# Masked cross-attention followed by a top-1 routed mixture of experts

A Trainium2 kernel in raw Bass, and a series of changes to it. Each change is traced through the code, then its result is given.

Five engine streams are written out by hand in one block and ordered only by semaphores; `W` emits a wait when the engine has not already waited for that count. The main loop of `NS` = 256 steps runs the attention: the tensor engine does projections, scores and transposes, the scalar engine exponentials and PSUM copies, the vector engine maxima, splits and routing, and the gpsimd engine normalises the exponentials and scatters each routed row into 128-row tiles of `XS`, one expert per tile. A second pipeline then runs up to `NT` = 96 tiles: sync loads a tile into the `TXR` ring, the vector engine normalises it, the tensor engine transposes it and does two matmuls around the scalar engine's `Relu`, the vector engine adds the residual into `TY`, and the gpsimd engine scatters `TY` to `out`. The flag `EF` chooses between overlapping the first 24 tiles with the end of the attention (`usual`, `side_by_side`) and running them after it (`general`, `one_by_one`). Most tile rings lie in `STG`, over the weight staging pieces that the attention has finished with.

## The inputs

The reference program's inputs, by name, type and shape:

~~~text
x: float32 [32, 256, 256]
ctx_1024: float32 [32, 256, 256]
mask_BxS2_bf0: bool [32, 256]
L0_xattn_Wq: float32 [256, 1024]
L0_xattn_Wk: float32 [256, 1024]
L0_xattn_Wv: float32 [256, 1024]
L0_xattn_Wo: float32 [1024, 256]
L0_xattn_bo: float32 [256]
L0_ffn_router_w: float32 [32, 256]
L0_ffn_router_b: float32 [32]
L0_ffn_weights1: float32 [32, 256, 64]
L0_ffn_bias1: float32 [32, 64]
L0_ffn_weights2: float32 [32, 64, 256]
L0_ffn_bias2: float32 [32, 256]
~~~

## The kernel

This version passes the check below. Parts that the changes do not touch are left out, as marked.

~~~python
import numpy as np
import concourse.bass as bass
import concourse.mybir as mybir
from contextlib import ExitStack
F32 = mybir.dt.float32
F32R = mybir.dt.float32r
BF16 = mybir.dt.bfloat16
I32 = mybir.dt.int32
U32 = mybir.dt.uint32
U8 = mybir.dt.uint8
ALU = mybir.AluOpType
ACT = mybir.ActivationFunctionType
AX = mybir.AxisListType
NB = 32
NS = 256
NE = 32
NT = 96
ROW = 260
FMAX = float(np.finfo(np.float32).max)
EARLY = 24
SURE = 64
STEP = 4
MASKED = FMAX / 2
LT = 2
LP = 3
LO = 4
NX, NY = 20, 8
LY = 6
PIECES = ["q0", "k0", "v0", "q1", "k1", "v1", "q2", "k2", "v2", "v3", "q3", "k3", "o0", "o1", "o2", "o3"]
FIRST = 5
LATER = {0: [5, 6], 1: [7, 8], 2: [9, 10], 3: [11, 12], 4: [13], 6: [14], 8: [15]}
V0 = [(0, 0, -1, "ML"), (1, 0, -1, "OL"), (0, 1, 2, "OL"), (1, 1, 2, "OR"), (0, 2, 3, "OL"), (1, 2, 3, "OR"),
      (0, 3, 4, "MR"), (1, 3, 5, "MR")]
PE_ORDER = ["s0 s1 q k p v o"] * 8
ACT_ORDER = ["o v x y c w e0 e1 q t0 t1"] * 8
DVE_ORDER = ["o r m0 s m1 s m2 s c m3 s a s l s l q0 s l q1 s l q2 s l q3 s l"] * 8
POOL_ORDER = ["P0 P1 n0 n1", "A n0 n1", "B K n0 n1", "C n0 n1", "M n0 n1", "n0 n1", "R0 R1 R2 n0 n1", "X0 X1 X2 n0 n1"]
def split_by(name):
    return PIECES.index(name) + 1
def ev_router(b):
    return 8 * (b + 2) + 2 - LP if b < NB - 1 else NS + 2
def ev_rank(b):
    return min(8 * (b + 2) + 4 - LP, NS + 1) if b < NB - 1 else NS + 3
def xattn_moe(nc, ctxT, x, mask, wp, bo, rwT, rb, w1, b1T, w2a, kf, ki, out):
    es = ExitStack()
    sems = {}
    def sem(name):
        if name not in sems:
            sems[name] = es.enter_context(nc.semaphore(name))
        return sems[name]
    def sb(name, shape, d=F32):
        return es.enter_context(nc.sbuf_tensor(name, shape, d))
    XS = nc.dram_tensor("xs_tiles", (NT * 128, ROW), F32, kind="Internal").ap()
    UD = nc.dram_tensor("u_rows", (NB, 256), F32, kind="Internal").ap()
    with es:
        with nc.sbuf_tensor("WQKV", [128, 6, 2, 1024], F32R) as WQKV:
            Wqh, Wql, Wkh, Wkl, Wvh, Wvl = (WQKV[:, k, :, :] for k in range(6))
        W2 = sb("W2", [128, 8192])
        W1 = sb("W1", [128, 4096])
        Woh, Wol = sb("Woh", [128, 8, 256], F32R), sb("Wol", [128, 8, 256], F32R)
        STG = sb("STG", [128, 16, 512])
        B1 = sb("B1", [64, NE])
        RW = sb("RW", [128, 2, NE])
        RB = sb("RB", [128, 2 * NE])
        BO = sb("BO", [128, 256])
        KF = sb("KF", [128, 672])
        KI = sb("KI", [128, 64], I32)
        IDN, CMK, IOE = KF[:, 0:128], KF[:, 128:512], KF[:, 512:544]
        LTM, ON = sb("LTM", [128, 128], BF16), sb("ON", [128, 128], BF16)
        MHALF = sb("MHALF", [128, 2])
        CT = [sb(f"CT{k}", [128, 2, 256]) for k in range(2)]
        X = [sb(f"X{k}", [128, 2, 256]) for k in range(2)]
        XN = sb("XN", [128, 2, 256])
# ... lines 74 to 80 left out
        VV = sb("VV", [128, 4096])
        V = [VV[:, 2048 * k:2048 * k + 2048].rearrange("p (n c) -> p n c", n=2) for k in range(2)]
        MU = [sb(f"MU{k}", [128, 256], U8) for k in range(2)]
        KB = sb("KB", [128, 256])
        MB = [sb(f"MB{k}", [128, 384]) for k in range(2)]
        UB = sb("UB", [128, 256])
        XB = [sb(f"XB{k}", [128, 2, 256]) for k in range(2)]
        DA = [sb(f"DA{k}", [128, 2]) for k in range(2)]
        XR = [sb(f"XR{k}", [128, 2, ROW]) for k in range(2)]
        X2 = sb("X2", [128, 2, 256])
        X2T = sb("X2T", [128, 2, 256])
        ZR = sb("ZR", [128, ROW])
        QKA = [sb(f"QKA{k}", [128, 512], F32R) for k in range(2)]
        QKB = [sb(f"QKB{k}", [128, 512], F32R) for k in range(2)]
        KLA = [sb(f"KLA{k}", [128, 256], F32R) for k in range(2)]
        KLB = [sb(f"KLB{k}", [128, 256], F32R) for k in range(2)]
        QK = (QKA, QKB)
        KL = (KLA, KLB)
        P = [sb(f"P{k}", [128, 2, 384]) for k in range(3)]
        PT = [sb(f"PT{k}", [128, 2, 384]) for k in range(3)]
        BI = [sb(f"BI{k}", [128, 4]) for k in range(3)]
        SU = [sb(f"SU{k}", [128, 4]) for k in range(3)]
        RC = [sb(f"RC{k}", [128, 4]) for k in range(3)]
        OTh = [sb(f"OTh{k}", [128, 256], F32R) for k in range(2)]
        OTl = [sb(f"OTl{k}", [128, 256], F32R) for k in range(2)]
        LG = sb("LG", [128, 2, NE])
        M8 = sb("M8", [128, 2, 8])
        I8 = sb("I8", [128, 2, 8], U32)
        IXF = sb("IXF", [128, 2])
        OHB = sb("OHB", [128, 2, NE], BF16)
        CU = [sb(f"CU{k}", [128, NE], BF16) for k in range(2)]
        RK = sb("RK", [128, 96])
        CAP, OFF1, END = (sb(n, [128, NE]) for n in ("CAP", "OFF1", "END"))
        ra, rb_ = sb("ra", [128, NE + 1]), sb("rb_", [128, NE + 1])
        rg = [sb(f"rg{k}", [128, NE + 1]) for k in range(2)]
        rd, rf, rm = (sb(f"r{k}", [128, NE]) for k in range(3))
        SEL, SLR, SLM = (sb(n, [128, 2, NE]) for n in ("SEL", "SLR", "SLM"))
        SLF = sb("SLF", [128, 2])
        SLI = [sb(f"SLI{k}", [128, 2], I32) for k in range(2)]
        MF = sb("MF", [1, NB], U8)
        MFm = sb("MFm", [1, 1])
        FLG = sb("FLG", [1, 1], I32)
        EI = sb("EI", [1, NT], I32)
        LOW = sb("LOW", [1, 2])
        EF, CNT = sb("EF", [1, 1], I32), sb("CNT", [1, 1], I32)
        ps = [es.enter_context(nc.psum_tensor(f"ps{k}", [128, 512], F32)) for k in range(8)]
        SBK, TBK = ps[0:2], ps[2:4]
        PVB, QKK, OUTB, MI = ps[4], ps[5], ps[6], ps[7]
        def v0_place(i):
            m, h = V0[i][3]
            return (MI if m == "M" else OUTB)[:, (0 if h == "L" else 256):(256 if h == "L" else 512)]
        def x_bank(g):
            return OUTB if g == 1 else MI
        def piece(i):
            w, j = PIECES[i][0], int(PIECES[i][1])
            if w == "o":
                d = [m[:, 2 * j:2 * j + 2, :] for m in (Woh, Wol)]
            else:
                d = [m[:, :, 256 * j:256 * j + 256] for m in {"q": (Wqh, Wql), "k": (Wkh, Wkl), "v": (Wvh, Wvl)}[w]]
            return STG[:, i, :].rearrange("p (a b) -> p a b", a=2), d[0], d[1]
        def rings():
            flat, at = STG[:, :, :].rearrange("p a b -> p (a b)"), 0
            for n, size in ((12, ROW), (5, 128), (3, 256), (4, 256), (4, 128), (NY, 256)):
                yield [flat[:, at + size * k:at + size * (k + 1)] for k in range(n)]
                at += n * size
        TXR, TW1, TX2, TXT, THT, TY = rings()
        TXR += [VV[:, ROW * k:ROW * k + ROW] for k in range(NX - 12)]
        waited = {}
        def W(e, name, val):
            key = (id(e), name)
            if val > 0 and waited.get(key, 0) < val:
                waited[key] = val
                e.wait_ge(sem(name), val)
        def chain(e, first=None):
            last = [first]
            def link(name, counts, fn, alone=False):
                if last[0] is not None and not alone:
                    W(e, *last[0])
                fn().then_inc(sem(name), 1)
                counts[name] = counts.get(name, 0) + 1
                last[0] = (name, counts[name])
            return link
        def fork(e, reg, general, usual, counts=None):
            w0, c0 = dict(waited), dict(counts or {})
            with e.If(reg > 0):
                general()
            w1, c1 = dict(waited), dict(counts or {})
            for d, d0 in ((waited, w0), (counts, c0)):
                if d is not None:
                    d.clear()
                    d.update(d0)
            with e.Else():
                usual()
            assert c1 == (counts or {})
            for k in list(waited):
                waited[k] = min(waited[k], w1.get(k, 0))
        def blocks(e, count, it, lag):
            def more(k):
                if k < NT:
                    w0 = dict(waited)
                    with e.If(count > k):
                        for j in range(k, k + STEP):
                            it(j, NT)
                        more(k + STEP)
                    waited.clear()
                    waited.update(w0)
                    with e.Else():
                        finish(k)
                else:
                    finish(k)
            def finish(k):
                for j in range(k, k + lag):
                    it(j, k)
            more(SURE)
        def side_by_side(tail, it):
            for k in range(EARLY):
                for f in tail.get(k, []):
                    f()
                it(k, NT)
        def one_by_one(tail, it):
            for k in sorted(tail):
                for f in tail[k]:
                    f()
            for k in range(EARLY):
                it(k, NT)
        def lazily(f, b, count):
            got = []
            def item(k):
                if not got:
                    got.extend(f(b))
                got[k]()
            return [lambda k=k: item(k) for k in range(count)]
        def h_place(m):
            q = 64 * (m % 2) if m >= EARLY else 0
            return ps[2 + m // 2 % 2][q:q + 64, (128 * (m % 2) if m < EARLY else 0):][:, 0:128]
        QI = ((0, 256), (256, 384))
        with nc.Block() as block:
            @block.sync
            def _(e):
                def load_x(b):
                    W(e, "g_xb", b - 1)
                    e.dma_start(X[b % 2][:, :, :], x[b].rearrange("(n p) c -> p n c", p=128)).then_inc(sem(f"l_x{b % 2}"), 16)
                def load_c(b):
                    W(e, "v_c", b - 1)
                    e.dma_start(CT[b % 2][:, :, :], ctxT[b].rearrange("(k p) t -> p k t", p=128)).then_inc(sem(f"l_c{b % 2}"), 16)
                def load_m(b):
                    W(e, "g_kb", b - 1)
                    e.dma_start(MU[b % 2][:, :], mask[b].partition_broadcast(128)).then_inc(sem(f"l_m{b % 2}"), 16)
                def load_u(b):
                    W(e, "g_xb", b)
                    e.dma_start(UB[:, :], UD[b].partition_broadcast(128)).then_inc(sem("l_ub"), 16)
                def load_w(*which):
                    for i in which:
                        e.dma_start(STG[:, i, :], wp[i]).then_inc(sem(f"l_w{i}"), 16)
                load_x(0)
                e.dma_start(IDN, kf[:, 0:128]).then_inc(sem("l_id"), 16)
                e.dma_start(MF[:, :], mask[:, 0:1].rearrange("b o -> o b"), allow_slow_non_contiguous=True).then_inc(sem("l_mf"), 16)
                load_w(0, 1)
                load_c(0)
# ... lines 240 to 268 left out
                for t in range(NS):
# ... lines 270 to 272 left out
                    if t == 5:
                        e.dma_start(RW[:, :, :], rwT).then_inc(sem("l_r"), 16)
                        for n in range(2):
                            e.dma_start(RB[:, NE * n:NE * n + NE], rb.partition_broadcast(128)).then_inc(sem("l_r"), 16)
                        e.dma_start(KI[:, :], ki).then_inc(sem("l_r"), 16)
                    if p == 1 and b + 2 < NB:
# ... lines 279 to 284 left out
                    if 6 <= t < 22:
                        e.dma_start(XS.rearrange("(n p) c -> p n c", p=128)[:, 6 * t - 36:6 * t - 30, :],
                                    ZR[:, :].unsqueeze(1).to_broadcast([128, 6, ROW])).then_inc(sem("l_pre"), 16)
                    if t == NS - 8:
                        W(e, "p_v", 8 * (NB - 1))
                        e.dma_start(W1[:, :], w1).then_inc(sem("l_e1"), 16)
                        e.dma_start(B1[:, :], b1T).then_inc(sem("l_e1"), 16)
                    if t == NS - 2:
                        W(e, "p_qk", NS)
                        e.dma_start(W2[0:65, :], w2a).then_inc(sem("l_e2"), 16)
                def load_e(a, z):
                    e.dma_start(EI[:, a:z], XS.bitcast(I32).rearrange("(n p) c -> p n c", p=128)[0:1, a:z, 259:260]
                                .rearrange("p n c -> p (n c)"), allow_slow_non_contiguous=True).then_inc(sem("l_ei1" if a else "l_ei0"), 16)
                def packed(b):
                    for k in range(2):
                        W(e, f"g_sc{k}", 32 * ((b - k) // 2 + 1))
                def tile(k, n):
                    if k < n:
                        if k >= 12:
                            W(e, "p_pv", NS)
                        if k >= NX:
                            W(e, f"g_o{(k - NX) % NY}", 16 * ((k - NX) // NY + 1))
                        e.dma_start(TXR[k % NX], XS[k * 128:(k + 1) * 128, :]).then_inc(sem(f"l_t{k % NX}"), 16)
                    else:
                        for q in range(NY):
                            W(e, f"g_o{q}", 16 * len(range(q, n, NY)))
                def usual():
                    packed(NB - 3)
                    load_e(0, EARLY)
                    for k in range(EARLY):
                        tile(k, NT)
                    packed(NB - 1)
                    load_e(EARLY, NT)
                def general():
                    packed(NB - 1)
                    load_e(0, EARLY)
                    load_e(EARLY, NT)
                    for k in range(EARLY):
                        tile(k, NT)
                W(e, "v_ef", 1)
                fork(e, e.value_load(EF[0:1, 0:1]), general, usual)
                for k in range(EARLY, SURE):
                    tile(k, NT)
                W(e, "v_cnt", 1)
                blocks(e, e.value_load(CNT[0:1, 0:1]), tile, 1)
            @block.tensor
            def _(e):
                def mm(out_, l, r, start, stop=False):
                    return e.matmul(out_, l, r, start=start, stop=stop, skip_group_check=True)
                def mm3(out_, lh, ll, rh, rl, start, stop):
                    mm(out_, lh, rh, start)
                    mm(out_, lh, rl, False)
                    return mm(out_, ll, rh, False, stop)
# ... lines 338 to 382 left out
                def qk(t):
                    proj(t, 0)
                    proj(t, 1)
# ... lines 386 to 413 left out
                def outp(u):
                    b, p = u // 8, u % 8
                    W(e, "v_o", u + 1)
                    if b == 0:
                        W(e, "v_w", split_by(f"o{p // 2}"))
                        W(e, "a_v0", 6)
                    if p == 0:
                        W(e, "v_x1", b)
                    for n in range(2):
                        i = mm3(OUTB[:, 256 * n:256 * n + 256], OTh[u % 2][:, 128 * n:128 * n + 128],
                                OTl[u % 2][:, 128 * n:128 * n + 128], Woh[:, p, :], Wol[:, p, :], p == 0 and n == 0, p == 7)
                    i.then_inc(sem("p_o"), 1)
                def two(dst, src, k):
                    for n in range(2):
                        i = e.transpose(dst[:, 256 + 128 * n:384 + 128 * n], src[:, n, 128 * k:128 * k + 128], IDN)
                    return i
                def tx(g):
                    b, k = g // 2, g % 2
                    W(e, "g_xn", b + 1)
                    two(x_bank(g), XN, k).then_inc(sem("p_x"), 1)
                def tx2(g):
                    b, k = g // 2, g % 2
                    W(e, "g_x2", b + 1)
                    two(MI, X2, k).then_inc(sem("p_x2"), 1)
                def vtile(dst, b, n, q):
                    W(e, "v_c", b + 1)
# ... lines 440 to 452 left out
                def misc(t):
# ... lines 454 to 468 left out
                    if b + 1 < NB:
                        vtile(MI[:, 0:256], b + 1, p // 4, p % 4).then_inc(sem("p_v"), 1)
                W(e, "l_id", 16)
                tx(0)
# ... lines 473 to 520 left out
                def tx2_last(k):
                    W(e, "a_v", 8 * (NB - 1))
                    W(e, "a_x2", 2 * NB - 2)
                    W(e, "v_n2", 1)
                    for n in range(2):
                        i = e.transpose(MI[:, 256 * k + 128 * n:256 * k + 128 * n + 128], X2[:, n, 128 * k:128 * k + 128], IDN)
                    i.then_inc(sem("p_x2"), 1)
                def last_router():
                    W(e, "v_rk", NB - 1)
                    router(NB - 1).then_inc(sem("p_pv"), 1)
                def last_rank(b):
                    W(e, "v_o", NS)
                    W(e, "v_lg", b + 1)
                    rank(b).then_inc(sem("p_pv"), 1)
                def last_pv():
                    W(e, "v_lg", NB - 1)
                    pv(NS - 1).then_inc(sem("p_pv"), 1)
                def tail():
                    return {0: [last_pv, lambda: outp(NS - 2)], 1: [lambda: outp(NS - 1), lambda: last_rank(NB - 2)],
                            4: [lambda: tx2_last(0), lambda: tx2_last(1)], 5: [last_router], 7: [lambda: last_rank(NB - 1)]}
                def tile(k, n):
                    m = k - 4
                    if 0 <= m < n:
                        W(e, "l_ei0" if m < EARLY else "l_ei1", 16)
                        ex = e.value_load(EI[0:1, m:m + 1], min_val=0, max_val=NE - 1)
                    if k < n:
                        W(e, "a_e", 4 * NS)
                        W(e, "v_tx", k + 1)
                        W(e, "a_tx", k - 1)
                        for j in range(2):
                            i = e.transpose(ps[k % 2][:, 128 * j:128 * j + 128], TX2[k % 3][:, 128 * j:128 * j + 128], IDN)
                        i.then_inc(sem("p_tx"), 1)
                    if k % 2 == 0 and 2 <= k <= n:
                        W(e, "a_t0", NS)
                        W(e, "a_t1", NS)
                        W(e, "a_tx", k)
                        W(e, "v_tw", k)
                        W(e, "a_h", k - 4)
                        pair = [(q, j) for q in (k - 2, k - 1) for j in range(2)]
                        for q, j in pair if k <= EARLY else sorted(pair, key=lambda v: v[1]):
                            i = mm(h_place(q), TW1[q % 5][:, 64 * j:64 * j + 64], TXT[q % 4][:, 128 * j:128 * j + 128], j == 0, j == 1)
                        i.then_inc(sem("p_h"), 1)
                    if 0 <= m < n:
                        W(e, "v_q", NS)
                        W(e, "v_x1", NB)
                        W(e, "l_e2", 16)
                        W(e, "a_h", m + 1)
                        W(e, "g_one", 1)
                        W(e, "v_y", m - 2)
                        W(e, "a_x2", 2 * NB if m == 2 else 0)
                        mm(ps[5 + m % 3][:, 0:256], THT[m % 4][0:65, :], W2[0:65, bass.ds(ex * 256, 256)], True, True).then_inc(sem("p_y"), 1)
                W(e, "v_ef", 1)
                fork(e, e.value_load(EF[0:1, 0:1]), lambda: one_by_one(tail(), tile), lambda: side_by_side(tail(), tile))
                for k in range(EARLY, SURE):
                    tile(k, NT)
                W(e, "v_cnt", 1)
                blocks(e, e.value_load(CNT[0:1, 0:1]), tile, 4)
            @block.scalar
            def _(e):
                def exps(t, h):
                    for it in range(2):
                        a, z = QI[it]
                        c = 2 * h + it
                        W(e, "v_m", 4 * t + 2 * h + 2)
                        W(e, "p_t", 2 * (t - 3) + h + 1)
                        e.activation(P[t % 3][:, h, a:z], SBK[h][:, a:z], ACT.Exp, bias=BI[t % 3][:, c:c + 1], scale=-1.0,
                                     accum_out=SU[t % 3][:, c:c + 1]).then_inc(sem("a_e"), 1)
                def ev_t(u, h):
                    W(e, "p_t", 2 * u + h + 1)
                    W(e, "p_pv", u - 2)
                    e.copy(PT[u % 3][:, h, :], TBK[h][:, 0:384]).then_inc(sem(f"a_t{h}"), 1)
                def ev_q(t):
                    W(e, "p_qk", t + 1)
                    e.copy(QKA[t % 2][0:64, :], QKK[0:64, :]).then_inc(sem("a_q"), 1)
                    e.copy(QKB[t % 2][64:128, :], QKK[64:128, :]).then_inc(sem("a_q"), 1)
                def ev_o(u):
                    W(e, "p_pv", u + 1)
                    W(e, "p_o", u - 1)
                    e.copy(OTh[u % 2][:, :], PVB[:, 0:256]).then_inc(sem("a_o"), 1)
                def ev_x(g):
                    b, k = g // 2, g % 2
                    W(e, "p_x", g + 1)
                    e.copy(xTh[b % 2][:, k, :], x_bank(g)[:, 256:512]).then_inc(sem("a_x"), 1)
# ... lines 604 to 614 left out
                def ev_x2(g):
                    W(e, "p_x2", g + 1)
                    e.copy(X2T[:, g % 2, :], MI[:, 256:512]).then_inc(sem("a_x2"), 1)
                def ev_v0(t):
                    for i, (n, q, step, where) in enumerate(V0):
# ... lines 620 to 622 left out
                def hi_w(i):
                    w, h, l = piece(i)
                    W(e, f"l_w{i}", 16)
                    e.copy(h, w).then_inc(sem("a_w"), 1)
# ... lines 627 to 636 left out
                ev_q(1)
                ev_c(1)
                for t in range(NS + 2):
                    b, p = t // 8, t % 8
                    g = t - 1
                    for w in ACT_ORDER[p].split():
                        if w in "vxy":
                            W(e, "p_v", min(t, 8 * (NB - 1)))
                        if w == "o" and 0 <= t - LP - 1 < NS:
                            ev_o(t - LP - 1)
                        if w == "v" and 0 <= g < 8 * (NB - 1):
                            ev_v(g)
                            ev_v0(g)
                        if w == "x" and 0 <= g < 8 * (NB - 1) and g % 8 in (1, 2):
# ... lines 651 to 661 left out
                            exps(t, int(w[1]))
                        if w == "q" and t + 2 < NS:
                            ev_q(t + 2)
                        if w[0] == "t" and 0 <= t - LT < NS:
                            ev_t(t - LT, int(w[1]))
                def x2_last(k):
                    W(e, "p_x2", 2 * NB)
                    e.copy(X2T[:, k, :], MI[:, 256 * k:256 * k + 256]).then_inc(sem("a_x2"), 1)
                def tail():
                    return {0: [lambda: ev_o(NS - 2)], 1: [lambda: ev_o(NS - 1)], 4: [lambda: x2_last(0), lambda: x2_last(1)]}
                def tile(k, n):
                    h = k % 2 == 0 and 2 <= k <= n
                    if h:
                        W(e, "l_ei0" if k <= EARLY else "l_ei1", 16)
                        ex = [e.value_load(EI[0:1, m:m + 1], min_val=0, max_val=NE - 1) for m in (k - 2, k - 1)]
                    if k < n:
                        W(e, "p_tx", k + 1)
                        W(e, "p_h", (k - 4) // 2 + 1)
                        e.copy(TXT[k % 4], ps[k % 2][:, 0:256]).then_inc(sem("a_tx"), 1)
                    if h:
                        W(e, "l_e1", 32)
                        W(e, "p_h", k // 2)
                        for x_, m in zip(ex, (k - 2, k - 1)):
                            W(e, "p_y", m - 3)
                            e.activation(THT[m % 4][0:64, :], h_place(m), ACT.Relu,
                                         bias=B1[:, bass.ds(x_, 1)]).then_inc(sem("a_h"), 1)
                W(e, "v_ef", 1)
                fork(e, e.value_load(EF[0:1, 0:1]), lambda: one_by_one(tail(), tile), lambda: side_by_side(tail(), tile))
                for k in range(EARLY, SURE):
                    tile(k, NT)
                W(e, "v_cnt", 1)
                blocks(e, e.value_load(CNT[0:1, 0:1]), tile, 1)
            @block.vector
            def _(e):
                n_ = {}
                def maxes(t, h):
                    for it in range(2):
                        a, z = QI[it]
                        c = 2 * h + it
                        def f(a=a, z=z, c=c):
# ... lines 702 to 704 left out
                            e.tensor_tensor_reduce(out=SBK[h][:, a:z], in0=SBK[h][:, a:z], in1=MB[t // 8 % 2][:, a:z],
                                                   scale=-0.125, scalar=FMAX, op0=ALU.add, op1=ALU.min,
                                                   accum_out=BI[t % 3][:, c:c + 1]).then_inc(sem("v_m"), 1)
                        yield f
# ... lines 709 to 715 left out
                def recip(t):
                    W(e, "a_e", 4 * t + 4)
                    e.reciprocal(RC[t % 3][:, :], SU[t % 3][:, :]).then_inc(sem("v_r"), 1)
                def lo_q(t):
                    k = t % 2
                    A, B = slice(0, 64), slice(64, 128)
                    def sub(dst, rows, c, h):
                        W(e, "a_q", 2 * t + h + 1)
                        return e.tensor_tensor(dst, QKK[rows, c:c + 256], QK[h][k][rows, c:c + 256].bitcast(F32), ALU.subtract)
# ... lines 725 to 743 left out
                def stats(c, src, st, mv):
                    return [lambda n=n: c("v_l", n_, lambda: e.bn_stats(st[:, n, :], src(n)), alone=n > 0) for n in range(2)] + \
                           [lambda n=n: c("v_l", n_, lambda: e.bn_aggr(mv(n), st[:, n, :]), alone=n > 0) for n in range(2)]
# ... lines 747 to 750 left out
                def x1(b, n):
                    W(e, "p_o", 8 * b + 8)
                    W(e, "g_xb", b + 1)
                    W(e, f"g_sc{b % 2}", 32 * (b // 2))
                    if n == 0:
                        W(e, "v_da", b + 1)
                    i = e.scalar_tensor_tensor(out=XR[b % 2][:, n, 0:256], in0=OUTB[:, 256 * n:256 * n + 256],
                                               scalar=DA[b % 2][:, 1:2] if n == 0 else 1.0, in1=XB[b % 2][:, n, :],
                                               op0=ALU.mult, op1=ALU.add)
                    if n == 1:
                        i.then_inc(sem("v_x1"), 1)
                def ln2a(b):
                    c = chain(e, ("v_x1", b + 1))
                    r = XR[b % 2]
                    return stats(c, lambda n: r[:, n, 0:256], st2, lambda n: r[:, n, 256:258]) + [
                        lambda: c("v_e2", n_, lambda: e.tensor_scalar(r[:, :, 257], r[:, :, 257], 1e-5, None, op0=ALU.add))]
                def route1(b):
                    c = chain(e, ("p_pv", ev_router(b)))
                    W(e, "a_o", min(ev_router(b), NS))
                    W(e, "l_r", 64)
                    ri = XR[b % 2].bitcast(I32)
                    new = CU[(b + 1) % 2][:, :]
                    ops = [("v_lg", 0, lambda: e.tensor_tensor(LG[:, :, :].rearrange("p a b -> p (a b)"), PVB[:, 256:320], RB[:, :], ALU.add))]
                    for n in range(2):
                        ops.append(("v_c1", n, lambda n=n: e.max(M8[:, n, :], LG[:, n, :])))
                    for n in range(2):
                        ops.append(("v_c1", n, lambda n=n: e.max_index(I8[:, n, :], M8[:, n, :], LG[:, n, :])))
                    ops.append(("v_c1", 0, lambda: e.tensor_copy(IXF[:, :], I8[:, :, 0])))
                    ops.append(("v_c1", 1, lambda: e.tensor_copy(ri[:, :, 259], I8[:, :, 0])))
                    for n in range(2):
                        ops.append((("v_c1", "v_oh")[n], n, lambda n=n: e.tensor_scalar(OHB[:, n, :], IOE, IXF[:, n:n + 1], None, op0=ALU.is_equal)))
                    ops.append(("v_c1", 1, lambda: e.tensor_copy(ri[:, :, 258], KI[:, 2 * b:2 * b + 2])))
                    ops.append(("v_c1", 0, lambda: e.tensor_tensor(new, CU[b % 2][:, :], OHB[:, 0, :], ALU.add)))
                    ops.append(("v_c1", 0, lambda: e.tensor_tensor(new, new, OHB[:, 1, :], ALU.add)))
                    return [lambda o=o: c(o[0], n_, o[2], alone=o[1]) for o in ops]
                def route2(b):
                    c = chain(e, ("p_pv", ev_rank(b)))
                    W(e, "a_o", min(ev_rank(b), NS))
                    W(e, "v_c2", n_.get("v_c2", 0))
                    cb, ob, fb = (w[:, :].unsqueeze(1).to_broadcast([128, 2, NE]) for w in (CAP, OFF1, rf))
                    tot, R = RK[:, 64:96], RK[:, 0:64].rearrange("p (n c) -> p n c", n=2)
                    g = rg[b % 2]
                    ops = [
                        ("v_rk", 0, lambda: e.tensor_copy(RK[:, :], PVB[:, 320:416])),
                        ("v_c2", 0, lambda: e.tensor_tensor(ra[:, 1:NE + 1], CAP[:, :], tot, ALU.is_lt)),
                        ("v_c2", 1, lambda: e.scalar_tensor_tensor(out=rb_[:, 1:NE + 1], in0=CAP[:, :], scalar=128.0, in1=tot, op0=ALU.add, op1=ALU.is_lt)),
                        ("v_c2", 1, lambda: e.tensor_tensor(SEL[:, :, :], R, cb, ALU.is_ge)),
                        ("v_c2", 1, lambda: e.tensor_tensor(SLR[:, :, :], R, ob, ALU.add)),
                        ("v_c2", 0, lambda: e.tensor_tensor_scan(g[:, :], ra[:, :], rb_[:, :], rg[1 - b % 2][:, NE:NE + 1], op0=ALU.add, op1=ALU.add)),
                        ("v_c2", 0, lambda: e.scalar_tensor_tensor(out=rf[:, :], in0=g[:, 0:NE], scalar=128.0, in1=END[:, :], op0=ALU.mult, op1=ALU.subtract)),
                        ("v_c2", 0, lambda: e.tensor_tensor(SEL[:, :, :], SEL[:, :, :], fb, ALU.mult)),
                        ("v_c2", 1, lambda: e.tensor_tensor(rm[:, :], rf[:, :], ra[:, 1:NE + 1], ALU.mult)),
                        ("v_c2", 0, lambda: e.tensor_tensor(SLR[:, :, :], SLR[:, :, :], SEL[:, :, :], ALU.add)),
                        ("v_c2", 1, lambda: e.tensor_tensor(rd[:, :], ra[:, 1:NE + 1], rb_[:, 1:NE + 1], ALU.add)),
                        ("v_c2", 0, lambda: e.tensor_tensor(SLM[:, :, :], SLR[:, :, :], OHB[:, :, :], ALU.mult)),
                        ("v_c2", 1, lambda: e.tensor_tensor(OFF1[:, :], OFF1[:, :], rm[:, :], ALU.add)),
                        ("v_c2", 0, lambda: e.reduce_sum(SLF[:, :], SLM[:, :, :], AX.X)),
                        ("v_c2", 1, lambda: e.scalar_tensor_tensor(out=CAP[:, :], in0=rd[:, :], scalar=128.0, in1=CAP[:, :], op0=ALU.mult, op1=ALU.add)),
                        ("v_sl", 0, lambda: e.tensor_copy(SLI[b % 2][:, :], SLF[:, :])),
                        ("v_c2", 1, lambda: e.tensor_tensor(END[:, :], CAP[:, :], OFF1[:, :], ALU.add)),
                    ]
                    if b == NB - 3:
                        ops += [
                            ("v_c2", 0, lambda: e.tensor_reduce(out=LOW[:, 0:1], in_=END[0:1, :], axis=AX.X, op=ALU.min)),
                            ("v_c2", 0, lambda: e.tensor_scalar(LOW[:, 1:2], LOW[:, 0:1], 128.0 * EARLY + 128, None, op0=ALU.is_lt)),
                            ("v_ef", 0, lambda: e.tensor_copy(EF[:, :], LOW[:, 1:2])),
                        ]
                    if b == NB - 1:
                        ops += [("v_cnt", 0, lambda: e.tensor_copy(CNT[:, :], g[0:1, NE:NE + 1]))]
                    return [lambda o=o: c(o[0], n_, o[2], alone=o[1]) for o in ops]
# ... lines 821 to 853 left out
                with e.If(e.value_load(FLG[0:1, 0:1]) > 0):
# ... lines 855 to 859 left out
                    e.wait_ge(sem("u_pe"), 1)
                    e.tensor_copy(XB[1][:, 0, :], ps[0][:, 0:256]).then_inc(sem("u_cp"), 1)
                    e.wait_ge(sem("u_pe"), 2)
                    e.tensor_copy(XB[1][0:NB, 1, :], ps[1][0:NB, 0:256]).then_inc(sem("u_cp"), 1)
                small, large, recips = [], [], 0
                for t in range(NS + 2):
# ... lines 866 to 908 left out
                def norm_last():
                    W(e, "g_r2", NB)
                    W(e, "g_x2", NB - 1)
                    W(e, "p_x2", 2 * NB - 2)
                    r = XR[(NB - 1) % 2]
                    for n in range(2):
                        i = e.tensor_scalar(X2[:, n, :], r[:, n, 0:256], r[:, n, 256:257], r[:, n, 257:258], op0=ALU.subtract, op1=ALU.mult)
                    i.then_inc(sem("v_n2"), 1)
                def tail():
                    a1, a2, z1, z2 = (lazily(f, b, n) for b in (NB - 2, NB - 1) for f, n in ((route1, 12), (route2, 17 + b % 2)))
                    ln = lazily(ln2a, NB - 1, 5)
                    return {0: [lambda: lo_o(NS - 2)] + a1[0:6], 1: [lambda: lo_o(NS - 1)] + a1[6:12],
                            2: a2[0:1] + [lambda: x1(NB - 1, 0), lambda: x1(NB - 1, 1)] + ln[0:2], 3: ln[2:5] + a2[1:5],
                            4: [norm_last] + a2[5:9], 5: a2[9:17], 6: z1[0:5], 7: z1[5:12], 8: z2[0:9], 9: z2[9:18]}
                expert = {}
                def load_expert(k):
                    W(e, "l_ei0" if k < EARLY else "l_ei1", 16)
                    return e.value_load(EI[0:1, k:k + 1], min_val=0, max_val=NE - 1)
                def tile(k, n):
                    if k < n:
                        ex = expert.pop(k) if k in expert else load_expert(k)
                        W(e, f"l_t{k % NX}", 16 * (k // NX + 1))
                        W(e, "p_tx", k - 2)
                        r = TXR[k % NX]
                        e.tensor_scalar(TX2[k % 3], r[:, 0:256], r[:, 256:257], r[:, 257:258],
                                        op0=ALU.subtract, op1=ALU.mult).then_inc(sem("v_tx"), 1)
                        W(e, "p_h", (k - 5) // 2 + 1)
                        W(e, "l_e1", 32)
                        e.tensor_copy(TW1[k % 5], W1[:, bass.ds(ex * 128, 128)]).then_inc(sem("v_tw"), 1)
                        if k + 1 < n and k + 1 != EARLY:
                            expert[k + 1] = load_expert(k + 1)
                    m = k - LY
                    if 0 <= m < n:
                        W(e, "p_y", m + 1)
                        W(e, f"g_o{m % NY}", 16 * (m // NY))
                        e.scalar_tensor_tensor(out=TY[m % NY], in0=ps[5 + m % 3][:, 0:256], scalar=0.0, in1=TXR[m % NX][:, 0:256],
                                               op0=ALU.max, op1=ALU.add).then_inc(sem("v_y"), 1)
                W(e, "v_ef", 1)
                fork(e, e.value_load(EF[0:1, 0:1]), lambda: one_by_one(tail(), tile), lambda: side_by_side(tail(), tile), n_)
                for k in range(EARLY, SURE):
                    tile(k, NT)
                W(e, "v_cnt", 1)
                blocks(e, e.value_load(CNT[0:1, 0:1]), tile, LY)
            @block.gpsimd
            def _(e):
                def norm(t, h):
                    W(e, "v_r", t + 1)
                    for it in range(2):
                        a, z = QI[it]
                        c = 2 * h + it
                        i = e.tensor_scalar(P[t % 3][:, h, a:z], P[t % 3][:, h, a:z], RC[t % 3][:, c:c + 1], 1.0,
                                            op0=ALU.mult, op1=ALU.mult)
                    i.then_inc(sem("g_n"), 1)
                def key_bias(b):
                    W(e, f"l_m{b % 2}", 16 * (b // 2 + 1))
# ... lines 964 to 971 left out
                def mask_clamp(b):
                    W(e, "g_ma", b + 1)
                    e.tensor_scalar(MB[b % 2][:, :], MB[b % 2][:, :], 0.0, -MASKED, op0=ALU.min, op1=ALU.max).then_inc(sem("g_mb"), 1)
                def rows0(b):
                    W(e, f"l_x{b % 2}", 16 * (b // 2 + 1))
# ... lines 977 to 980 left out
                def rows1(b):
                    W(e, "v_da", b + 1)
                    e.tensor_scalar(UB[:, :], UB[:, :], DA[b % 2][:, 0:1], 1.0, op0=ALU.mult, op1=ALU.mult).then_inc(sem("g_ud"), 1)
                def rows2(b):
                    e.tensor_tensor(XB[b % 2][:, 1, :], X[b % 2][:, 1, :], BO[:, :], ALU.add)
                    W(e, "g_xa", b + 1)
                    W(e, "g_ud", b + 1)
                    e.tensor_tensor(XB[b % 2][:, 0, :], XB[b % 2][:, 0, :], UB[:, :], ALU.add).then_inc(sem("g_xb"), 1)
                def norm_rows(b, var, mean, neg, src, dst, e_in, e_r, e_n, e_out, waits):
                    def first():
# ... lines 991 to 1003 left out
                def ln1(b):
                    return norm_rows(b, mv1[:, :, 1], mv1[:, :, 0], nm[0], lambda n: X[b % 2][:, n, :], XN,
                                     "v_e1", "g_r1", "g_n1", "g_xn", [("p_x", 2 * b)])
                def ln2(b):
                    r = XR[b % 2]
                    return norm_rows(b, r[:, :, 257], r[:, :, 256], nm[1], lambda n: r[:, n, 0:256], X2,
                                     "v_e2", "g_r2", "g_n2", "g_x2", [("p_x2", 2 * b), ("l_u", 16)])
                def pack(b, ns=(0, 1)):
                    W(e, "v_sl", b + 1)
                    W(e, "g_r2", b + 1)
                    W(e, "l_pre", 256)
                    for n in ns:
                        e.indirect_dma_start(XS, bass.IndirectOffsetOnAxis(ap=SLI[b % 2][:, n:n + 1], axis=0),
                                             XR[b % 2][:, n, :], None, bounds_check=NT * 128 - 1,
                                             oob_is_err=False).then_inc(sem(f"g_sc{b % 2}"), 16)
# ... lines 1019 to 1030 left out
                mask_clamp(0)
                for f in ln1(1):
                    f()
                for t in range(NS):
                    b, p = t // 8, t % 8
                    if t == 12:
                        W(e, "g_n", 2 * t)
                        W(e, "g_xb", 2)
                        for w in THT:
                            i = e.memset(w[64:65, :], 1.0)
                        i.then_inc(sem("g_one"), 1)
                        W(e, "g_one", 1)
                    if t == NS - 2:
                        pack(NB - 3)
                    for w in POOL_ORDER[p].split():
                        k = int(w[1:] or 0)
                        if w[0] == "n" and t < NS:
                            norm(t, k)
# ... lines 1049 to 1065 left out
                def tail():
                    return {3: [ln2(NB - 1)[0]], 6: [lambda: pack(NB - 2)], 10: [lambda: pack(NB - 1)]}
                def tile(k, n):
                    m = k - LY
                    if 0 <= m < n:
                        W(e, "v_y", m + 1)
                        e.indirect_dma_start(out, bass.IndirectOffsetOnAxis(ap=TXR[m % NX][:, 258:259].bitcast(I32), axis=0),
                                             TY[m % NY], None, bounds_check=NB * 256 - 1, oob_is_err=False).then_inc(sem(f"g_o{m % NY}"), 16)
                W(e, "v_ef", 1)
                fork(e, e.value_load(EF[0:1, 0:1]), lambda: one_by_one(tail(), tile), lambda: side_by_side(tail(), tile))
# ... lines 1076 to 1079 left out
def kernel(x, ctx_1024, mask_BxS2_bf0, L0_xattn_Wq, L0_xattn_Wk, L0_xattn_Wv, L0_xattn_Wo, L0_xattn_bo, L0_ffn_router_w,
# ... lines 1081 to 1084 left out
    def kt(w, k):
        w = np.asarray(w)
        return w.reshape(k, 128, -1).transpose(1, 0, 2).reshape(128, -1)
    def piece(n):
        w, j = {"q": L0_xattn_Wq, "k": L0_xattn_Wk, "v": L0_xattn_Wv, "o": L0_xattn_Wo}[n[0]], 256 * int(n[1])
        w = np.asarray(w)
        return kt(w[j:j + 256] if n[0] == "o" else w[:, j:j + 256], 2)
# ... lines 1092 to 1106 left out
    for name, a in ins:
        a = np.ascontiguousarray(a)
        arrays[f"in_{name}"] = a
        args.append(nc.dram_tensor(f"in_{name}", a.shape, _mybir.dt.from_np(a.dtype), kind="ExternalInput").ap())
    args.append(nc.dram_tensor("out", (8192, 256), _mybir.dt.float32, kind="ExternalOutput").ap())
# ... lines 1112 to 1115 left out
~~~

## The check

Each version is built for the chip and then run in the instruction-level simulator with its race detector on. The run must end, and the outputs must be finite and agree with the reference within bounds. A version can fail by a data race (a PSUM bank conflict among them), a semaphore race, a deadlock, NaN or inf, wrong values, a read of memory that it has not written, or a refusal by the build. The simulator fills memory that was never written with NaN and refuses most reads of bytes that still belong to an earlier tile.

## Change 1, to the kernel above

~~~diff
--- before.py
+++ after.py
@@ -25,7 +25,7 @@
 LP = 3
 LO = 4
 NX, NY = 20, 8
-LY = 6
+LY = 4
 PIECES = ["q0", "k0", "v0", "q1", "k1", "v1", "q2", "k2", "v2", "v3", "q3", "k3", "o0", "o1", "o2", "o3"]
 FIRST = 5
 LATER = {0: [5, 6], 1: [7, 8], 2: [9, 10], 3: [11, 12], 4: [13], 6: [14], 8: [15]}
@@ -294,7 +294,7 @@
                         e.dma_start(W2[0:65, :], w2a).then_inc(sem("l_e2"), 16)
                 def load_e(a, z):
                     e.dma_start(EI[:, a:z], XS.bitcast(I32).rearrange("(n p) c -> p n c", p=128)[0:1, a:z, 259:260]
-                                .rearrange("p n c -> p (n c)"), allow_slow_non_contiguous=True).then_inc(sem("l_ei1" if a else "l_ei0"), 16)
+                                .rearrange("p n c -> p (n c)"), allow_slow_non_contiguous=True).then_inc(sem("l_ei"), 16)
                 def packed(b):
                     for k in range(2):
                         W(e, f"g_sc{k}", 32 * ((b - k) // 2 + 1))
@@ -539,9 +539,9 @@
                     return {0: [last_pv, lambda: outp(NS - 2)], 1: [lambda: outp(NS - 1), lambda: last_rank(NB - 2)],
                             4: [lambda: tx2_last(0), lambda: tx2_last(1)], 5: [last_router], 7: [lambda: last_rank(NB - 1)]}
                 def tile(k, n):
-                    m = k - 4
+                    m = k - 3
                     if 0 <= m < n:
-                        W(e, "l_ei0" if m < EARLY else "l_ei1", 16)
+                        W(e, "l_ei", 16 if m < EARLY else 32)
                         ex = e.value_load(EI[0:1, m:m + 1], min_val=0, max_val=NE - 1)
                     if k < n:
                         W(e, "a_e", 4 * NS)
@@ -566,15 +566,14 @@
                         W(e, "l_e2", 16)
                         W(e, "a_h", m + 1)
                         W(e, "g_one", 1)
-                        W(e, "v_y", m - 2)
-                        W(e, "a_x2", 2 * NB if m == 2 else 0)
-                        mm(ps[5 + m % 3][:, 0:256], THT[m % 4][0:65, :], W2[0:65, bass.ds(ex * 256, 256)], True, True).then_inc(sem("p_y"), 1)
+                        W(e, "v_y", m - 1)
+                        mm(ps[5 + m % 2][:, 0:256], THT[m % 4][0:65, :], W2[0:65, bass.ds(ex * 256, 256)], True, True).then_inc(sem("p_y"), 1)
                 W(e, "v_ef", 1)
                 fork(e, e.value_load(EF[0:1, 0:1]), lambda: one_by_one(tail(), tile), lambda: side_by_side(tail(), tile))
                 for k in range(EARLY, SURE):
                     tile(k, NT)
                 W(e, "v_cnt", 1)
-                blocks(e, e.value_load(CNT[0:1, 0:1]), tile, 4)
+                blocks(e, e.value_load(CNT[0:1, 0:1]), tile, 3)
             @block.scalar
             def _(e):
                 def exps(t, h):
@@ -640,8 +639,6 @@
                     b, p = t // 8, t % 8
                     g = t - 1
                     for w in ACT_ORDER[p].split():
-                        if w in "vxy":
-                            W(e, "p_v", min(t, 8 * (NB - 1)))
                         if w == "o" and 0 <= t - LP - 1 < NS:
                             ev_o(t - LP - 1)
                         if w == "v" and 0 <= g < 8 * (NB - 1):
@@ -672,7 +669,7 @@
                 def tile(k, n):
                     h = k % 2 == 0 and 2 <= k <= n
                     if h:
-                        W(e, "l_ei0" if k <= EARLY else "l_ei1", 16)
+                        W(e, "l_ei", 16 if k <= EARLY else 32)
                         ex = [e.value_load(EI[0:1, m:m + 1], min_val=0, max_val=NE - 1) for m in (k - 2, k - 1)]
                     if k < n:
                         W(e, "p_tx", k + 1)
@@ -766,7 +763,6 @@
                         lambda: c("v_e2", n_, lambda: e.tensor_scalar(r[:, :, 257], r[:, :, 257], 1e-5, None, op0=ALU.add))]
                 def route1(b):
                     c = chain(e, ("p_pv", ev_router(b)))
-                    W(e, "a_o", min(ev_router(b), NS))
                     W(e, "l_r", 64)
                     ri = XR[b % 2].bitcast(I32)
                     new = CU[(b + 1) % 2][:, :]
@@ -785,7 +781,6 @@
                     return [lambda o=o: c(o[0], n_, o[2], alone=o[1]) for o in ops]
                 def route2(b):
                     c = chain(e, ("p_pv", ev_rank(b)))
-                    W(e, "a_o", min(ev_rank(b), NS))
                     W(e, "v_c2", n_.get("v_c2", 0))
                     cb, ob, fb = (w[:, :].unsqueeze(1).to_broadcast([128, 2, NE]) for w in (CAP, OFF1, rf))
                     tot, R = RK[:, 64:96], RK[:, 0:64].rearrange("p (n c) -> p n c", n=2)
@@ -922,7 +917,7 @@
                             4: [norm_last] + a2[5:9], 5: a2[9:17], 6: z1[0:5], 7: z1[5:12], 8: z2[0:9], 9: z2[9:18]}
                 expert = {}
                 def load_expert(k):
-                    W(e, "l_ei0" if k < EARLY else "l_ei1", 16)
+                    W(e, "l_ei", 16 if k < EARLY else 32)
                     return e.value_load(EI[0:1, k:k + 1], min_val=0, max_val=NE - 1)
                 def tile(k, n):
                     if k < n:
~~~

The change shortens the expert-tile pipeline (`LY` 4, tensor engine one step earlier), alternates the tensor engine's second matmul over two PSUM banks, merges `l_ei0` and `l_ei1` into `l_ei`, and drops `p_v` and `a_o` waits. Two things are to be checked: whether the vector engine's `TY` step reads the bank each `p_y` matmul wrote, and whether `l_ei` at 16 means `EI[:, 0:EARLY]` has landed.

The tensor engine writes tile `m` to `ps[5 + m % 2]`: tiles 0 to 4 go to `ps5`, `ps6`, `ps5`, `ps6`, `ps5`. The `TY` step keeps `in0=ps[5 + m % 3][:, 0:256]`, so tiles 0 to 3 are read from `ps5`, `ps6`, `ps7`, `ps5`. Tile 3's read of `ps5` waits for `p_y` at 4. Tile 4's matmul writes `ps5` after `v_y` at `m - 1` = 3, which counts the reads of tiles 0 to 2 only. Nothing orders these two, and the Trainium skill (PSUM — Partial Sum Buffer) states that two engines on one bank and quadrant collide. The read of `ps7` for tile 2 is a second fault, a wrong value that shows only when outputs are compared.

In `usual`, `load_e(EARLY, NT)` follows `tile(20, NT)`, which waited for `g_o0` at 16. Tile 0's scatter depends on a matmul that waited for `l_ei` at 16 with only the first load issued, so 16 means the early entries. `general` issues both loads together, where 16 can mix them; the bank fault needs neither arm in particular.

The vector engine's read for tile 3 races tile 4's matmul.

Verdict: it fails with a data race.

Result: the version failed with a data race.

~~~text
PsumBankConflict: PSUM bank conflict (core 0): DVE READ(ps5) and the earlier PE WRITE(ps5) both use PSUM bank 5, partitions 0-31, and nothing orders them: the earlier instruction is PE instruction #11425 and engine DVE is only synchronized with PE instructions through #11414. Two engines may not access one 2048-byte PSUM bank within the same 32-partition quadrant at the same time, reads included and whether or not their bytes overlap (here partitions 0-127 on PE and 0-127 on DVE): the bank is one single-ported RAM per partition and the hardware does not arbitrate. On trn2 the NEFF runs to completion and NRT reports TRAINIUM_NC_ERROR_TYPE_PSUM_COLLISION (NRT_EXEC_COMPLETED_WITH_ERR, code 1004), a colliding read can return corrupted data and a colliding Activation or DVE write is mostly dropped; measured for every pairing of a PE write, an Activation read or write and a DVE read or write in one block, clean across quadrants and across banks. Order the two with a semaphore wait, or put them on different banks. (neuron-cc's scheduler fences such pairs, in a pass concourse does not run; Tile serializes the accesses to each PSUM bank.)
[cut]
~~~

## Change 2, to the kernel above

This one passes the check and is taken as given; some later changes start from it.

~~~diff
--- before.py
+++ after.py
@@ -294,7 +294,7 @@
                         e.dma_start(W2[0:65, :], w2a).then_inc(sem("l_e2"), 16)
                 def load_e(a, z):
                     e.dma_start(EI[:, a:z], XS.bitcast(I32).rearrange("(n p) c -> p n c", p=128)[0:1, a:z, 259:260]
-                                .rearrange("p n c -> p (n c)"), allow_slow_non_contiguous=True).then_inc(sem("l_ei1" if a else "l_ei0"), 16)
+                                .rearrange("p n c -> p (n c)"), allow_slow_non_contiguous=True).then_inc(sem("l_ei"), 16)
                 def packed(b):
                     for k in range(2):
                         W(e, f"g_sc{k}", 32 * ((b - k) // 2 + 1))
@@ -541,7 +541,7 @@
                 def tile(k, n):
                     m = k - 4
                     if 0 <= m < n:
-                        W(e, "l_ei0" if m < EARLY else "l_ei1", 16)
+                        W(e, "l_ei", 16 if m < EARLY else 32)
                         ex = e.value_load(EI[0:1, m:m + 1], min_val=0, max_val=NE - 1)
                     if k < n:
                         W(e, "a_e", 4 * NS)
@@ -640,8 +640,6 @@
                     b, p = t // 8, t % 8
                     g = t - 1
                     for w in ACT_ORDER[p].split():
-                        if w in "vxy":
-                            W(e, "p_v", min(t, 8 * (NB - 1)))
                         if w == "o" and 0 <= t - LP - 1 < NS:
                             ev_o(t - LP - 1)
                         if w == "v" and 0 <= g < 8 * (NB - 1):
@@ -672,7 +670,7 @@
                 def tile(k, n):
                     h = k % 2 == 0 and 2 <= k <= n
                     if h:
-                        W(e, "l_ei0" if k <= EARLY else "l_ei1", 16)
+                        W(e, "l_ei", 16 if k <= EARLY else 32)
                         ex = [e.value_load(EI[0:1, m:m + 1], min_val=0, max_val=NE - 1) for m in (k - 2, k - 1)]
                     if k < n:
                         W(e, "p_tx", k + 1)
@@ -766,7 +764,6 @@
                         lambda: c("v_e2", n_, lambda: e.tensor_scalar(r[:, :, 257], r[:, :, 257], 1e-5, None, op0=ALU.add))]
                 def route1(b):
                     c = chain(e, ("p_pv", ev_router(b)))
-                    W(e, "a_o", min(ev_router(b), NS))
                     W(e, "l_r", 64)
                     ri = XR[b % 2].bitcast(I32)
                     new = CU[(b + 1) % 2][:, :]
@@ -785,7 +782,6 @@
                     return [lambda o=o: c(o[0], n_, o[2], alone=o[1]) for o in ops]
                 def route2(b):
                     c = chain(e, ("p_pv", ev_rank(b)))
-                    W(e, "a_o", min(ev_rank(b), NS))
                     W(e, "v_c2", n_.get("v_c2", 0))
                     cb, ob, fb = (w[:, :].unsqueeze(1).to_broadcast([128, 2, NE]) for w in (CAP, OFF1, rf))
                     tot, R = RK[:, 64:96], RK[:, 0:64].rearrange("p (n c) -> p n c", n=2)
@@ -922,7 +918,7 @@
                             4: [norm_last] + a2[5:9], 5: a2[9:17], 6: z1[0:5], 7: z1[5:12], 8: z2[0:9], 9: z2[9:18]}
                 expert = {}
                 def load_expert(k):
-                    W(e, "l_ei0" if k < EARLY else "l_ei1", 16)
+                    W(e, "l_ei", 16 if k < EARLY else 32)
                     return e.value_load(EI[0:1, k:k + 1], min_val=0, max_val=NE - 1)
                 def tile(k, n):
                     if k < n:
~~~

## Change 3, on top of change 2

~~~diff
--- before.py
+++ after.py
@@ -25,7 +25,7 @@
 LP = 3
 LO = 4
 NX, NY = 20, 8
-LY = 6
+LY = 4
 PIECES = ["q0", "k0", "v0", "q1", "k1", "v1", "q2", "k2", "v2", "v3", "q3", "k3", "o0", "o1", "o2", "o3"]
 FIRST = 5
 LATER = {0: [5, 6], 1: [7, 8], 2: [9, 10], 3: [11, 12], 4: [13], 6: [14], 8: [15]}
@@ -539,7 +539,7 @@
                     return {0: [last_pv, lambda: outp(NS - 2)], 1: [lambda: outp(NS - 1), lambda: last_rank(NB - 2)],
                             4: [lambda: tx2_last(0), lambda: tx2_last(1)], 5: [last_router], 7: [lambda: last_rank(NB - 1)]}
                 def tile(k, n):
-                    m = k - 4
+                    m = k - 3
                     if 0 <= m < n:
                         W(e, "l_ei", 16 if m < EARLY else 32)
                         ex = e.value_load(EI[0:1, m:m + 1], min_val=0, max_val=NE - 1)
@@ -563,18 +563,19 @@
                     if 0 <= m < n:
                         W(e, "v_q", NS)
                         W(e, "v_x1", NB)
+                        W(e, "l_ei", 16 if m < EARLY else 32)
                         W(e, "l_e2", 16)
                         W(e, "a_h", m + 1)
                         W(e, "g_one", 1)
-                        W(e, "v_y", m - 2)
-                        W(e, "a_x2", 2 * NB if m == 2 else 0)
-                        mm(ps[5 + m % 3][:, 0:256], THT[m % 4][0:65, :], W2[0:65, bass.ds(ex * 256, 256)], True, True).then_inc(sem("p_y"), 1)
+                        W(e, "v_y", m - 1)
+                        ex = e.value_load(EI[0:1, m:m + 1], min_val=0, max_val=NE - 1)
+                        mm(ps[5 + m % 2][:, 0:256], THT[m % 4][0:65, :], W2[0:65, bass.ds(ex * 256, 256)], True, True).then_inc(sem("p_y"), 1)
                 W(e, "v_ef", 1)
                 fork(e, e.value_load(EF[0:1, 0:1]), lambda: one_by_one(tail(), tile), lambda: side_by_side(tail(), tile))
                 for k in range(EARLY, SURE):
                     tile(k, NT)
                 W(e, "v_cnt", 1)
-                blocks(e, e.value_load(CNT[0:1, 0:1]), tile, 4)
+                blocks(e, e.value_load(CNT[0:1, 0:1]), tile, 3)
             @block.scalar
             def _(e):
                 def exps(t, h):
@@ -663,7 +664,7 @@
                         if w[0] == "t" and 0 <= t - LT < NS:
                             ev_t(t - LT, int(w[1]))
                 def x2_last(k):
-                    W(e, "p_x2", 2 * NB)
+                    W(e, "p_x2", 2 * NB - 1 + k)
                     e.copy(X2T[:, k, :], MI[:, 256 * k:256 * k + 256]).then_inc(sem("a_x2"), 1)
                 def tail():
                     return {0: [lambda: ev_o(NS - 2)], 1: [lambda: ev_o(NS - 1)], 4: [lambda: x2_last(0), lambda: x2_last(1)]}
@@ -937,7 +938,7 @@
                     if 0 <= m < n:
                         W(e, "p_y", m + 1)
                         W(e, f"g_o{m % NY}", 16 * (m // NY))
-                        e.scalar_tensor_tensor(out=TY[m % NY], in0=ps[5 + m % 3][:, 0:256], scalar=0.0, in1=TXR[m % NX][:, 0:256],
+                        e.scalar_tensor_tensor(out=TY[m % NY], in0=ps[5 + m % 2][:, 0:256], scalar=0.0, in1=TXR[m % NX][:, 0:256],
                                                op0=ALU.max, op1=ALU.add).then_inc(sem("v_y"), 1)
                 W(e, "v_ef", 1)
                 fork(e, e.value_load(EF[0:1, 0:1]), lambda: one_by_one(tail(), tile), lambda: side_by_side(tail(), tile), n_)
@@ -1031,7 +1032,6 @@
                     b, p = t // 8, t % 8
                     if t == 12:
                         W(e, "g_n", 2 * t)
-                        W(e, "g_xb", 2)
                         for w in THT:
                             i = e.memset(w[64:65, :], 1.0)
                         i.then_inc(sem("g_one"), 1)
~~~

The change shortens the tile pipeline, puts `p_y` results in two PSUM banks, reloads `ex` before the matmul, splits the `x2_last` wait by half, and drops a `g_xb` wait. Two things are to be checked: whether `p_x2` at `2 * NB - 1 + k` covers the `MI` half that `x2_last(k)` copies, and whether `v_y` at `m - 1` frees bank `ps[5 + m % 2]` before its rewrite.

Each `tx2_last(k)` ends with one `then_inc(sem("p_x2"), 1)`, and the two calls supply the last two of `2 * NB` = 64 increments. The first fills `MI[:, 0:256]` and brings the count to 63; the second fills `MI[:, 256:512]`. The tensor engine's `tail()` lists them together at key 4, and the second waits for nothing new: its `W(e, "a_x2", 2 * NB - 2)` asks for the 62 copies the first call already required.

`x2_last(0)` now waits for `2 * NB - 1 + 0` = 63 and copies `MI[:, 0:256]`. Those columns are complete, but `MI` is `ps[7]`, 512 fp32 columns, one whole bank. At 63 the second pair of transposes is free to write the right half while the scalar engine reads the left. The Trainium skill (PSUM — Partial Sum Buffer) states that this collides even at disjoint columns, so the copied half can be corrupted.

The other place holds. The previous tile in `ps[5 + m % 2]` is `m - 2`, and `v_y` at `m - 1` counts the reads of tiles 0 to `m - 2`. The unordered read of `ps[7]` remains.

Verdict: it fails with a data race.

Result: the version failed with a data race.

~~~text
PsumBankConflict: PSUM bank conflict (core 0): Activation READ(ps7) and the earlier PE WRITE(ps7) both use PSUM bank 7, partitions 0-31, and nothing orders them: the earlier instruction is PE instruction #11393 and engine Activation is only synchronized with PE instructions through #11391. Two engines may not access one 2048-byte PSUM bank within the same 32-partition quadrant at the same time, reads included and whether or not their bytes overlap (here partitions 0-127 on PE and 0-127 on Activation): the bank is one single-ported RAM per partition and the hardware does not arbitrate. On trn2 the NEFF runs to completion and NRT reports TRAINIUM_NC_ERROR_TYPE_PSUM_COLLISION (NRT_EXEC_COMPLETED_WITH_ERR, code 1004), a colliding read can return corrupted data and a colliding Activation or DVE write is mostly dropped; measured for every pairing of a PE write, an Activation read or write and a DVE read or write in one block, clean across quadrants and across banks. Order the two with a semaphore wait, or put them on different banks. (neuron-cc's scheduler fences such pairs, in a pass concourse does not run; Tile serializes the accesses to each PSUM bank.)
[cut]
~~~

## Change 4, on top of change 2

~~~diff
--- before.py
+++ after.py
@@ -25,7 +25,7 @@
 LP = 3
 LO = 4
 NX, NY = 20, 8
-LY = 6
+LY = 4
 PIECES = ["q0", "k0", "v0", "q1", "k1", "v1", "q2", "k2", "v2", "v3", "q3", "k3", "o0", "o1", "o2", "o3"]
 FIRST = 5
 LATER = {0: [5, 6], 1: [7, 8], 2: [9, 10], 3: [11, 12], 4: [13], 6: [14], 8: [15]}
@@ -539,7 +539,7 @@
                     return {0: [last_pv, lambda: outp(NS - 2)], 1: [lambda: outp(NS - 1), lambda: last_rank(NB - 2)],
                             4: [lambda: tx2_last(0), lambda: tx2_last(1)], 5: [last_router], 7: [lambda: last_rank(NB - 1)]}
                 def tile(k, n):
-                    m = k - 4
+                    m = k - 3
                     if 0 <= m < n:
                         W(e, "l_ei", 16 if m < EARLY else 32)
                         ex = e.value_load(EI[0:1, m:m + 1], min_val=0, max_val=NE - 1)
@@ -566,9 +566,8 @@
                         W(e, "l_e2", 16)
                         W(e, "a_h", m + 1)
                         W(e, "g_one", 1)
-                        W(e, "v_y", m - 2)
-                        W(e, "a_x2", 2 * NB if m == 2 else 0)
-                        mm(ps[5 + m % 3][:, 0:256], THT[m % 4][0:65, :], W2[0:65, bass.ds(ex * 256, 256)], True, True).then_inc(sem("p_y"), 1)
+                        W(e, "v_y", m - 1)
+                        mm(ps[5 + m % 2][:, 0:256], THT[m % 4][0:65, :], W2[0:65, bass.ds(ex * 256, 256)], True, True).then_inc(sem("p_y"), 1)
                 W(e, "v_ef", 1)
                 fork(e, e.value_load(EF[0:1, 0:1]), lambda: one_by_one(tail(), tile), lambda: side_by_side(tail(), tile))
                 for k in range(EARLY, SURE):
@@ -937,7 +936,7 @@
                     if 0 <= m < n:
                         W(e, "p_y", m + 1)
                         W(e, f"g_o{m % NY}", 16 * (m // NY))
-                        e.scalar_tensor_tensor(out=TY[m % NY], in0=ps[5 + m % 3][:, 0:256], scalar=0.0, in1=TXR[m % NX][:, 0:256],
+                        e.scalar_tensor_tensor(out=TY[m % NY], in0=ps[5 + m % 2][:, 0:256], scalar=0.0, in1=TXR[m % NX][:, 0:256],
                                                op0=ALU.max, op1=ALU.add).then_inc(sem("v_y"), 1)
                 W(e, "v_ef", 1)
                 fork(e, e.value_load(EF[0:1, 0:1]), lambda: one_by_one(tail(), tile), lambda: side_by_side(tail(), tile), n_)
@@ -1031,7 +1030,6 @@
                     b, p = t // 8, t % 8
                     if t == 12:
                         W(e, "g_n", 2 * t)
-                        W(e, "g_xb", 2)
                         for w in THT:
                             i = e.memset(w[64:65, :], 1.0)
                         i.then_inc(sem("g_one"), 1)
~~~

The change sets `LY` to 4, issues the second expert matmul one step earlier into two alternating PSUM banks, and removes the `g_xb` wait before the `THT` memset. Two things are to be checked: whether `v_y` at `m - 1` guarantees that `ps[5 + m % 2]` has been read before its rewrite, and whether the memset follows every read of the `STG` bytes under `THT`.

Tile `m` is written to `ps[5 + m % 2]` and read by the `TY` step from the same bank, with one `v_y` increment per tile in tile order. The bank's previous tile is `m - 2`; `W(e, "v_y", m - 1)` requires the reads of tiles 0 to `m - 2`, so that read is over. Tiles 0 and 1 take over `QKK` and `OUTB` behind `v_q` at `NS` and `v_x1` at `NB`. `ps7` is no longer written here, so the dropped `a_x2` wait has nothing to guard.

`THT` covers columns 5552 to 6063 of the flat `STG`, under pieces 10 and 11, `q3` and `k3`. Ahead of the memset, `norm(11, 1)` waits for `v_r` at 12, `recip(11)` for `a_e` at 48, those exponentials follow `ev_o(7)`, which waits for `p_o` at 6, and `outp(5)` waited for `v_w` at `split_by("o2")` = 15, past both pieces.

`g_xb` is raised by `rows2` on the gpsimd engine itself. `g_n` at 24 comes from `norm(11, 1)`, the last instruction before the memset, on all 128 partitions; each Q7 core is strictly FIFO, so it covers `rows2`.

Verdict: it passes the check.

Result: the version passed the check.

## Change 5, on top of change 4

~~~diff
--- before.py
+++ after.py
@@ -573,7 +573,7 @@
                 for k in range(EARLY, SURE):
                     tile(k, NT)
                 W(e, "v_cnt", 1)
-                blocks(e, e.value_load(CNT[0:1, 0:1]), tile, 4)
+                blocks(e, e.value_load(CNT[0:1, 0:1]), tile, 3)
             @block.scalar
             def _(e):
                 def exps(t, h):
@@ -667,16 +667,14 @@
                 def tail():
                     return {0: [lambda: ev_o(NS - 2)], 1: [lambda: ev_o(NS - 1)], 4: [lambda: x2_last(0), lambda: x2_last(1)]}
                 def tile(k, n):
-                    h = k % 2 == 0 and 2 <= k <= n
-                    if h:
-                        W(e, "l_ei", 16 if k <= EARLY else 32)
-                        ex = [e.value_load(EI[0:1, m:m + 1], min_val=0, max_val=NE - 1) for m in (k - 2, k - 1)]
                     if k < n:
                         W(e, "p_tx", k + 1)
                         W(e, "p_h", (k - 4) // 2 + 1)
                         e.copy(TXT[k % 4], ps[k % 2][:, 0:256]).then_inc(sem("a_tx"), 1)
-                    if h:
+                    if k % 2 == 0 and 2 <= k <= n:
+                        W(e, "l_ei", 16 if k <= EARLY else 32)
                         W(e, "l_e1", 32)
+                        ex = [e.value_load(EI[0:1, m:m + 1], min_val=0, max_val=NE - 1) for m in (k - 2, k - 1)]
                         W(e, "p_h", k // 2)
                         for x_, m in zip(ex, (k - 2, k - 1)):
                             W(e, "p_y", m - 3)
~~~

The change moves the scalar engine's `EI` register loads and `l_ei` wait after the `TXT` copy, and cuts the tensor engine's `blocks` lag from 4 to 3. Two things are to be checked: whether each `ex` is loaded after its `EI` entries land and before `B1` is indexed, and whether `finish` with lag 3 still issues every `p_y` matmul with `m < n`.

For even `k` from 2 to `n`, the scalar engine runs `W(e, "l_ei", 16 if k <= EARLY else 32)`, loads `ex` for tiles `k - 2` and `k - 1`, then issues the activations that index `B1[:, bass.ds(x_, 1)]`. At `k` = 24 the tiles are 22 and 23, inside the first 24 entries; from 26 the count is 32. In `usual` the second `load_e` follows `tile(20, NT)`, which waited for `g_o0` at 16, and tile 0's scatter depends on a matmul that waited for `l_ei` at 16 while only the first load was out. `general` issues both loads together, so 16 is no such proof there; the register load keeps the same count and only moves later. The `TXT` copy now ahead of it reads no `EI`.

`finish(k)` calls `it(j, k)` for `j` = `k`, `k + 1`, `k + 2`. With `m = k - 3` in `tile`, these issue tiles `k - 3`, `k - 2` and `k - 1`, and the even `j = k` issues the last `p_h` pair. A fourth call would have `m` equal to `n`, no transpose and no pair, so it issued nothing. All `n` matmuls are issued.

Verdict: it passes the check.

Result: the version passed the check.

## Change 6, on top of change 4

~~~diff
--- before.py
+++ after.py
@@ -24,7 +24,7 @@
 LT = 2
 LP = 3
 LO = 4
-NX, NY = 20, 8
+NX, NY = 12, 8
 LY = 4
 PIECES = ["q0", "k0", "v0", "q1", "k1", "v1", "q2", "k2", "v2", "v3", "q3", "k3", "o0", "o1", "o2", "o3"]
 FIRST = 5
@@ -140,7 +140,7 @@
             return STG[:, i, :].rearrange("p (a b) -> p a b", a=2), d[0], d[1]
         def rings():
             flat, at = STG[:, :, :].rearrange("p a b -> p (a b)"), 0
-            for n, size in ((12, ROW), (5, 128), (3, 256), (4, 256), (4, 128), (NY, 256)):
+            for n, size in ((NX, ROW), (5, 128), (3, 256), (4, 256), (4, 128), (NY, 256)):
                 yield [flat[:, at + size * k:at + size * (k + 1)] for k in range(n)]
                 at += n * size
         TXR, TW1, TX2, TXT, THT, TY = rings()
@@ -573,7 +573,7 @@
                 for k in range(EARLY, SURE):
                     tile(k, NT)
                 W(e, "v_cnt", 1)
-                blocks(e, e.value_load(CNT[0:1, 0:1]), tile, 4)
+                blocks(e, e.value_load(CNT[0:1, 0:1]), tile, 3)
             @block.scalar
             def _(e):
                 def exps(t, h):
~~~

The change reduces the `TXR` ring from 20 slots to 12, all inside `STG`, and cuts the tensor engine's `blocks` lag to 3. Two things are to be checked: whether the `g_o` wait before loading tile `k` guarantees that tile `k - NX` has no readers of its `TXR` slot left, and whether that wait can always be met while `usual` still holds back `load_e(EARLY, NT)`.

A `TXR` slot is read by the `TX2` step, by the `TY` step of the same tile, and by the scatter, whose index is `TXR[m % NX][:, 258:259]`. The scatter waits for `v_y` at `m + 1`, after both vector reads, and adds 16 to `g_o{m % NY}`. The load of tile `k` waits for that semaphore at `16 * ((k - NX) // NY + 1)`, the count of tile `k - 12`. The `TY` step of tile `m + 8` first waits for tile `m`'s 16, so one scatter at a time is in flight per semaphore and the count cannot mix. All readers are done. The 12 slots keep their columns in `STG`; `range(NX - 12)` adds none.

In `usual`, tiles 12 to 23 need the scatters of tiles 0 to 11 before `load_e(EARLY, NT)`. Tile `k - 12` is finished by the vector and gpsimd engines in step `k - 8`, which needs loads only up to `k - 8`, so the dependence descends. For `k` = 23 that is step 15, whose prefetch reaches `EI` entry 16, below 24: every `l_ei` wait there is 16. Lag 3 still issues matmuls `n - 3` to `n - 1`.

Verdict: it passes the check.

Result: the version passed the check.
